# A change to a kernel

A Trainium2 kernel in raw Bass. Each change is traced through the code before it is run; then its result is given, and at the end why.

## The inputs

From the reference program:

~~~python
kernel_name = 'mk_seq_preln_d1_jaxref_r4_f49497'
_drawn_inputs = setup_inputs
def setup_inputs(seed: int=0):
    np.random.seed(seed)
    _w = jnp.asarray
    def _L0_attn_setup():
        import jax, jax.numpy as jnp
        import numpy as np
        D_MODEL = 512
        GN_EPS = 1e-05
        key = jax.random.key(seed)
        ks = jax.random.split(key, 6)
        B, T, D = (4, 512, D_MODEL)
        s = 1.0 / np.sqrt(D)
        return {'x': jax.random.normal(ks[0], (B, T, D), dtype=jnp.float32), 'Wr': jax.random.normal(ks[1], (D, D), dtype=jnp.float32) * s, 'Wk': jax.random.normal(ks[2], (D, D), dtype=jnp.float32) * s, 'Wv': jax.random.normal(ks[3], (D, D), dtype=jnp.float32) * s, 'Wo': jax.random.normal(ks[4], (D, D), dtype=jnp.float32) * s, 'decay': jnp.ones((D,), dtype=jnp.float32) * 0.99, 'gn_weight': jnp.ones((D,), dtype=jnp.float32), 'gn_bias': jnp.zeros((D,), dtype=jnp.float32)}
    _L0_attn_in = _L0_attn_setup()
    def _L0_ffn_setup():
        import jax, jax.numpy as jnp
        import numpy as np
        E = 64
        K = 4
        H = 512
        I = 384
        C = 64
        B, S = (1, 512)
        key = jax.random.key(seed)
        ks = jax.random.split(key, 8)
        sh = 1.0 / np.sqrt(H).astype(np.float32)
        si = 1.0 / np.sqrt(I).astype(np.float32)
        return {'x': jax.random.normal(ks[0], (B, S, H), jnp.float32), 'w_router': jax.random.normal(ks[1], (E, H), jnp.float32) * sh, 'w_gate': jax.random.normal(ks[2], (E, H, I), jnp.float32) * sh, 'w_up': jax.random.normal(ks[3], (E, H, I), jnp.float32) * sh, 'w_down': jax.random.normal(ks[4], (E, I, H), jnp.float32) * si, 'w_sh_gate': jax.random.normal(ks[5], (H, I), jnp.float32) * sh, 'w_sh_up': jax.random.normal(ks[6], (H, I), jnp.float32) * sh, 'w_sh_down': jax.random.normal(ks[7], (I, H), jnp.float32) * si}
    _L0_ffn_in = _L0_ffn_setup()
    _d = {'L0_attn_x': _L0_attn_in['x'], 'L0_attn_Wr': _L0_attn_in['Wr'], 'L0_attn_Wk': _L0_attn_in['Wk'], 'L0_attn_Wv': _L0_attn_in['Wv'], 'L0_attn_Wo': _L0_attn_in['Wo'], 'L0_attn_decay': _L0_attn_in['decay'], 'L0_attn_gn_weight': _L0_attn_in['gn_weight'], 'L0_attn_gn_bias': _L0_attn_in['gn_bias'], 'L0_ffn_w_router': _L0_ffn_in['w_router'], 'L0_ffn_w_gate': _L0_ffn_in['w_gate'], 'L0_ffn_w_up': _L0_ffn_in['w_up'], 'L0_ffn_w_down': _L0_ffn_in['w_down'], 'L0_ffn_w_sh_gate': _L0_ffn_in['w_sh_gate'], 'L0_ffn_w_sh_up': _L0_ffn_in['w_sh_up'], 'L0_ffn_w_sh_down': _L0_ffn_in['w_sh_down']}
    _x0 = _d['L0_attn_x']
    _d['L0_attn_x'] = jax.random.normal(jax.random.fold_in(jax.random.key(seed), 1), (2, 1024, 512), dtype=_x0.dtype)
    del _x0
    return _d
def setup_inputs(seed=0):
    import zlib
    import numpy as np
    out = dict(_drawn_inputs(seed))
    spreads = {'L0_attn_decay': (0.9900000095367432, 0.2),
     'L0_attn_gn_weight': (1.0, 0.2),
     'L0_attn_gn_bias': (0.0, 0.1)}
    factors = {}
    for name, (base, spread) in spreads.items():
        noise = np.random.default_rng([zlib.crc32(name.encode()), seed]).standard_normal(out[name].shape)
        drawn = base * np.exp(spread * noise) if base else spread * noise
        out[name] = jnp.asarray(drawn.astype(out[name].dtype))
    for name, factor in factors.items():
        out[name] = (out[name] * factor).astype(out[name].dtype)
    return out
~~~

## The kernel

This version passes the check below. Parts that the changes do not touch are left out, as marked.

~~~python
import math
from contextlib import ExitStack
import concourse.bass as bass
from concourse import mybir
F32 = mybir.dt.float32
F32R = mybir.dt.float32r
U32 = mybir.dt.uint32
I32 = mybir.dt.int32
BF16 = mybir.dt.bfloat16
F16 = mybir.dt.float16
ALU = mybir.AluOpType
ACT = mybir.ActivationFunctionType
AX = mybir.AxisListType
P = 128
SEQS, T, D = 2, 1024, 512
TOKENS = SEQS * T
KC = D // P
TILES = T // P
HALF = 512
STEPS = KC * T // HALF
E, TOPK, I, C = 64, 4, 384, 64
IC = I // P
ROW = D + E
LN_EPS = 1e-5
SENTINEL, TAKEN = -3.0e38, -3.3e38
NORMS = 2 * TILES + 1
MEMBER = 4096.0
GROUPS = E // 4
MOST = math.log(1e10)
PAIRS = E // 2
W = KC * I
SLOTS = 3
PIECES = 1
FILL = 2 * PIECES * 16
ADD = 16
LEAD = 3
TAIL = 3
SHARED = TOKENS // P - LEAD
LATE = TOKENS // P - LEAD
FIRST = 1
# ... lines 41 to 46 stand in the diff
        def sem(name):
            return ctx.enter_context(nc.semaphore(name))
        def sem2(name):
            return [sem(f"{name}{u}") for u in range(2)]
        bank = [ctx.enter_context(nc.psum_tensor(f"bank{i}", [P, 512], F32)) for i in range(8)]
        ps_r, ps_k, ps_v, ps_t = bank[0:2], bank[2:4], bank[4:6], bank[6:8]
        ps_y, ps_l, ps_mean = [ps_r[0], ps_v[0], ps_r[1], ps_v[1]], ps_k, ps_k[1]
        ps_g, ps_u, ps_xt, ps_ht, ps_d = bank[0:2], bank[2:4], bank[4], bank[5], bank[6:8]
        start = (nc.sbuf_base + 63) // 64 * 64
        top = [start]
        def room(size):
            at = top[0]
            top[0] += size
            return at
        def tile(name, shape, dt=F32, at=None):
            size = 4
            for n in shape[1:]:
                size *= n
            return nc.alloc_sbuf_tensor_at(name, shape, dt, offset=room((size + 31) // 32 * 32) if at is None else at)
        K4 = 4 * T
        ident = tile("ident", [P, P])
        ident_half = tile("ident_half", [P, P], BF16)
        mean_mat = tile("mean_mat", [P, P])
# ... lines 70 to 76 stand in the diff
        wo_at = room(2 * KC * D * 4)
        wo_hi, wo_lo = (tile(f"wo_{n}", [P, KC, D], F32R, at=wo_at + i * KC * D * 4) for i, n in enumerate(("hi", "lo")))
        row_w, row_b = tile("row_w", [P, D]), tile("row_b", [P, D])
        w_at = [room(2 * 3 * W * 4) for _ in range(2)]
        assert 3 * 2 * KC * P == 2 * W
        w_parts = tile("w_parts", [P, KC, 3, 2, KC, P], F32R, at=w_at[0])
        w_hi, w_lo = ([w_parts[:, :, i, side, :, :] for i in range(3)] for side in range(2))
        ring_at = w_at[0] + 16 * K4
        RING = 4
        ring = [tile(f"ring{i}", [P, D], at=ring_at + i * 2048) for i in range(RING)]
        assert ring_at + RING * 2048 <= top[0]
        xhi_at = room(4 * K4)
        x_at = (xhi_at, w_at[0] + 12 * K4)
        x_hi, x_lo = ([tile(f"x_{part}{h}", [P, KC, HALF], F32R, at=x_at[h] + side * 2 * K4) for h in range(2)]
                      for side, part in enumerate(("hi", "lo")))
        scale_at, inv_at, out_at = room(4 * K4), room(4 * K4), room(8 * K4)
        scale, inv = tile("scale", [P, KC, T], at=scale_at), tile("inv", [P, KC, T], at=inv_at)
        out_parts = tile("out_parts", [P, 4, 2, KC, 2 * P], F32R, at=out_at)
        def out_half(side, c, h):
            return out_parts[:, 2 * h:2 * h + 2, side, c, :]
        def out_tile(side, c, i):
# ... lines 98 to 100 left out
        raw = [tile(f"{n}_raw", [P, KC, D], at=out_at + i * 2 * K4) for i, n in enumerate(("wr", "wv", "wk", "wo"))]
# ... lines 102 to 106 left out
        row = tile("row", [P, D], at=st_at)
        pos_i = tile("pos_i", [P, T], I32, at=st_at)
        xin_at, xn_at, xw_at = room(K4), room(K4), room(K4)
        xin = [tile(f"xin{u}", [P, D], at=a) for u, a in enumerate((xin_at, xin_at + 2048, st_at + 2048))]
        xn = [tile(f"xn{u}", [P, D], at=xn_at + u * 2048) for u in range(2)]
        kv = tile("kv", [P, HALF], at=xw_at)
        x2_second = tile("x2_second", [P, TILES, D], at=inv_at)
        x2 = [ring[n % RING] for n in range(TILES)] + [x2_second[:, n, :] for n in range(TILES)]
        xw_spots = [xw_at, xw_at + 2048, vx_at, vx_at + 2048]
        xw_ring = [tile(f"xw_ring{i}", [P, D], at=a) for i, a in enumerate(xw_spots)]
        xw = [xw_ring[n % 4] for n in range(TILES)] + [tile(f"xw{n}", [P, D], at=(xin_at if n < 2 else scale_at) + n * 2048) for n in range(TILES)]
        xwT_ring = [tile(f"xwT{i}", [P, KC, P], at=a) for i, a in enumerate((rx_at, rx_at + 2048, vx_at, vx_at + 2048))]
# ... lines 119 to 155 left out
        assert 4 * ROW * 4 + W * 4 + 2 * 2048 <= 2 * KC * D * 4 + 2 * D * 4
        sg = [tile(f"sg{n}", [P, I], at=None if n < 1 else xw_at) for n in range(2)]
        guT = [tile(f"guT{n}", [P, IC, P], at=None if n < 1 else st_at + 2048) for n in range(2)]
        y, y_low = tile("y", [P, D], F32R, at=ramp_at), tile("y_low", [P, D], F32R, at=logits_at)
        ym = [tile(f"ym{u}", [P, D], at=None if u < 1 else xw_at + I * 4) for u in range(2)]
        same = [tile(f"same{u}", [P, P], F32R) for u in range(2)]
        y_whole = tile("y_whole", [P, D], at=ramp_at)
        y_last = tile("y_last", [P, D], at=logits_at)
        across = tile("across", [P, P], at=logits_at + TILES * (E + 4) * 4)
        other_tok = [tile(f"other_tok{i}", [P, n * C], F16, at=a)
                     for i, (n, a) in enumerate(((16, key_at), (8, wo_at + 2 * KC * D * 4 + 2 * D * 4 - 1024), (8, xw_at + I * 4 + 2048)))]
        last_tok = tile("last_tok", [P, P], F16, at=st_at + 2048 + I * 4)
        late_at = inv_at + (LATE - TILES) * 2048
        yS = tile("yS", [P, 3, D], at=late_at)
# ... lines 170 to 173 left out
        extra = [[tile(f"extra{k}{e}", [P, W], at=a) for e, a in enumerate(places)]
                 for k, places in enumerate(((extra_at, extra_at + W * 4), (xin_at, wo_at + 4 * ROW * 4), (vx_at, extra_at - W * 4)))]
# ... lines 176 to 178 left out
        w_sb = [tile(f"w_sb{n}", [P, 3, 2, W], at=a) for n, a in enumerate(w_at)]
# ... lines 180 to 217 left out
        def batch(j):
            k = j - FIRST
            if k == SHARED - 1:
                return k - 1, k
            return tuple(t for t in (k - 2, k - 1) if t >= 0) if 0 < k < SHARED and k % 2 else ()
        def landed(j, u):
            return (2 * j + 1 + u + sum(len(batch(b)) for b in range(j + u))) * ADD
        def added_in(t):
            return next(j for j in range(GROUPS) if t in batch(j))
        def turned_stores(i):
            return 16 * len(range(i, LATE, 4))
        def need(eng, s, v):
            if v > 0:
                eng.wait_ge(s, v)
        dec_in, vectors_in = sem("dec_in"), sem("vectors_in")
        raw_in = [sem(f"raw_in{i}") for i in range(4)]
        router_in = sem("router_in")
        sh_full = sem("sh_full")
        ident_steps = sem("ident_steps")
        const_ready = sem("const_ready")
        setup = sem("setup")
# ... lines 239 to 245 stand in the diff
        xn_ready = sem("xn_ready")
        xn_turned = sem("xn_turned")
        xhi_ready, xlo_ready = sem("xhi_ready"), sem("xlo_ready")
        r_ready, k_ready, v_ready = sem("r_ready"), sem("k_ready"), sem("v_ready")
        sig_done, vcopy_done = sem("sig_done"), sem("vcopy_done")
        rscaled, vscaled = sem("rscaled"), sem("vscaled")
        kv_done, out_done = sem("kv_done"), sem("out_done")
        dve_seq = sem("dve_seq")
        pool_seq = sem("pool_seq")
        gpart_ready = sem("gpart_ready")
        gmean_ready = sem("gmean_ready")
        stat_done = sem("stat_done")
        outhi_done, outlo_done = sem("outhi_done"), sem("outlo_done")
        row_ready = sem("row_ready")
        xrow_done = sem("xrow_done")
        y_ready = sem("y_ready")
        x2_done, xw_ready = sem("x2_done"), sem("xw_ready")
        xw_turned, xwT_ready = sem("xw_turned"), sem("xwT_ready")
        logit_ready, logit_copied = sem("logit_ready"), sem("logit_copied")
        x2_stored, xw_stored, xwT_stored = ([sem(f"{n}{i}") for i in range(4)] for n in ("x2_stored", "xw_stored", "xwT_stored"))
        mask_ready, diff_ready, wgt_ready = sem("mask_ready"), sem("diff_ready"), sem("wgt_ready")
# ... lines 267 to 283 left out
        same_ready, midx_ready, m_ready = sem2("same_ready"), sem2("midx_ready"), sem2("m_ready")
        pair_tok_ready = sem("pair_tok_ready")
        added = sem("added")
        def xin_place(n):
            if n < TILES and n not in (4, 5):
                i = n % 6
                return ring[i], ring_full[i], 16 * (n // 6 + 1)
            if n < TILES:
                return xin[n % 2], xin_full[n % 2], 16
            i, u = divmod(n - TILES, 3)
            return xin[u], xin_full[u], 16 * (i + 1 + (u < 2))
        def xc_place(n):
            i = n % RING if n < TILES else (n - TILES) // 2
            before = 2 if i < 2 else 1
            return x2[n], ring_full[i], 16 * (before + (n // RING if n < TILES else TILES // RING) + 1)
        def tile_part(x, n):
            h, i = divmod(n % TILES, TILES // 2)
            return x[h][:, :, i * P:(i + 1) * P]
        def outputs(i, c):
            return raw[i][:, :, c * P:(c + 1) * P]
        def x_bank(n):
            return (ps_t[0], ps_t[1], ps_k[1], ps_v[1])[n] if n < 4 else ps_t[n % 2 if n < TILES else 1]
# ... lines 306 to 312 stand in the diff
            def then(self, ins, apart=False):
                self.n += 1
                ins.then_inc(self.s, 1)
                self.eng.wait_ge(self.s, self.base + self.n)
                if apart:
                    self.eng.nop(nofuse=True)
        block = ctx.enter_context(nc.Block())
        @block.sync
        def _(sp):
            def load_x(n, place):
                dst, full, _ = place(n)
                sp.dma_start(dst[:, :], x[n * P:(n + 1) * P, :]).then_inc(full, 16)
            def load_matrix(p, k):
                if k < 2 and p > SLOTS:
                    sp.wait_ge((g_ready, u_ready)[k][p % 2], p // 2 - 1)
                fill_matrix(sp, p, k)
            def load_down(p):
                sp.wait_ge(d_ready[p % 2], p // 2 - 1)
                fill_matrix(sp, p, 2)
            def load_shared_tile(t):
                sp.dma_start(xS[:, t % 2, :, :].rearrange("p c t -> p (c t)"),
                             xt_dram[t]).then_inc(xS_full[t % 2], 16)
            for n in range(2):
                load_x(n, xin_place)
            for n in range(2, 4):
# ... lines 338 to 345 stand in the diff
            sp.dma_start(router_sb[:, :, :], w_router.rearrange("(p c) n -> p c n", c=KC)).then_inc(router_in, 16)
            for n in range(6, TILES + 2):
                sp.wait_ge(xn_ready, n - 6 + 1 if n < TILES else n - TILES + 5)
                load_x(n, xin_place)
            sp.wait_ge(xn_ready, TILES)
            for n in range(RING):
                load_x(n, xc_place)
            sp.wait_ge(out_done, STEPS)
            load_x(TILES + 2, xin_place)
            for n in range(RING, TILES):
                sp.wait_ge(xn_ready, TILES + n - RING + 1)
                load_x(TILES + n - 1, xin_place)
                sp.wait_ge(x2_stored[n % RING], 16)
                sp.wait_ge(xw_ready, n - RING + 1)
                load_x(n, xc_place)
            sp.wait_ge(xn_ready, 2 * TILES - 3)
            load_x(2 * TILES - 1, xin_place)
            def load_second_rows(c):
                n = TILES + 2 * c
                sp.wait_ge(vscaled, STEPS + KC + c + 1)
                sp.dma_start(x2_second[:, 2 * c:2 * c + 2, :],
# ... lines 367 to 373 left out
            for k, w in enumerate((sh_gate, sh_up, sh_down)):
# ... lines 375 to 409 left out
            for i, (p, n) in enumerate(((0, 16), (16, 8), (24, 8))):
# ... lines 411 to 429 left out
        def _(pool):
# ... lines 431 to 438 left out
            def powers(count):
                for _ in range(count):
                    n = norms[0]
                    pool.wait_ge(var_ready, n + 1)
                    pool.tensor_tensor(rstd[n % 4][:, :], var_eps[n % 4][:, :], minus_half[:, :],
                                       ALU.pow).then_inc(rstd_ready, 1)
                    norms[0] += 1
            powers(1)
            pool.memset(mean_mat[:, :], 1.0 / P)
            pool.memset(ones[:, :], 1.0).then_inc(const_ready, 1)
            powers(3)
            def low(i, c):
                pool.wait_ge(hi_ready[i], c + 1)
                pool.tensor_tensor(w_lo[i][:, c, :, :], outputs(i, c), w_hi[i][:, c, :, :].bitcast(F32),
                                   ALU.subtract).then_inc(lo_ready[i], 1)
            pool.wait_ge(xn_ready, 4)
            low(0, 0)
            low(0, 1)
            low(2, 0)
            low(2, 1)
            low(0, 2)
            low(2, 2)
# ... lines 461 to 467 stand in the diff
                t = slice(h * HALF, (h + 1) * HALF)
                pool.wait_ge(vcopy_done, s + 1)
                if b == 0:
                    pool.wait_ge(inv_made, c + 1)
                pool.tensor_tensor(v_sb[u][:, :], v_sb[u][:, :], inv[:, c, t], ALU.mult).then_inc(vscaled, 1)
                pool.wait_ge(sig_done, s + 1)
                pool.tensor_tensor(r_sb[u][:, :], r_sb[u][:, :], scale[:, c, t], ALU.mult).then_inc(rscaled, 1)
            def out_low(s):
                u, c, h = s % 2, s % KC, s % STEPS // KC
                pool.wait_ge(outhi_done, s + 1)
                pool.tensor_tensor(out_half(1, c, h), by_quarter(r_sb[u][:, :]), out_half(0, c, h).bitcast(F32),
                                   ALU.subtract).then_inc(outlo_done, 1)
            def add_row(n):
                b = n // TILES
                _, full, value = xc_place(n)
                pool.wait_ge(row_ready, b + 1)
                pool.wait_ge(full, value)
                pool.tensor_tensor(x2[n][:, :], x2[n][:, :], row[:, :], ALU.add).then_inc(xrow_done, 1)
            def mask_weights(b):
                pool.wait_ge(exp_done, b + 1)
                pool.wait_ge(mask_ready, 2 * (b + 1))
                pool.tensor_tensor(wgt[:, :, :], wgt[:, :, :], mask[:, :, :], ALU.mult).then_inc(masked, 1)
            def scale_weights(b):
                pool.wait_ge(sums_ready, b + 1)
                pool.tensor_tensor(wgt[:, :, :], wgt[:, :, :], wsum[:, :, :].to_broadcast([P, TILES, E]),
                                   ALU.mult).then_inc(wgt_ready, 1)
            def shift_x():
                u = norms[0] % 4
                i, turned = divmod(norms[0] - TILES - 2, 2)
                if i >= 2:
                    pool.wait_ge(*((xn_ready, TILES + i) if turned else (xw_ready, i - 1)))
                powers(1)
                pool.wait_ge(rstd_ready, norms[0])
                pool.tensor_tensor(shift[u][:, :], neg_mean[u][:, :], rstd[u][:, :], ALU.mult).then_inc(shift_ready, 1)
            def store_weights(b):
                pool.wait_ge(wgt_ready, b + 1)
                pool.dma_start(xw_dram[b * T:(b + 1) * T, D:ROW].rearrange("(i p) e -> p i e", p=P),
                               wgt[:, :, :]).then_inc(wgt_stored, 16)
# ... lines 506 to 512 stand in the diff
                    pool.tensor_copy(ident_half[:, :], ident[:, :])
                    pool.iota(ramp[:, :], pattern=[[-1, HALF]], base=TOKENS, channel_multiplier=0,
                              allow_small_or_imprecise_dtypes=True).then_inc(const_ready, 1)
                if s:
                    out_low(s - 1)
            out_low(STEPS - 1)
            powers(2)
            add_row(0)
            add_row(1)
            for i in range(TILES):
                shift_x()
                if i + 1 < TILES:
                    shift_x()
                if i + 2 < TILES:
                    add_row(i + 2)
            for s in range(STEPS, 2 * STEPS):
                scale_step(s)
                if s > STEPS:
                    out_low(s - 1)
                if s == STEPS + 2:
                    mask_weights(0)
# ... lines 534 to 537 left out
            powers(1)
            add_row(TILES)
            add_row(TILES + 1)
            for n in range(TILES, 2 * TILES):
                powers(1)
# ... lines 543 to 591 left out
        def _(act):
            def turned_x(n):
                act.wait_ge(xn_turned, n + 1)
                if n == TILES:
                    act.wait_ge(k_ready, STEPS)
                act.activation(tile_part(x_hi, n), x_bank(n)[:, :].rearrange("p (c t) -> p c t", c=KC),
                               ACT.Copy).then_inc(xhi_ready, 1)
            def step(s):
# ... lines 600 to 614 left out
                act.activation(v_sb[u][:, :], ps_v[u][:, :], ACT.Copy).then_inc(vcopy_done, 1)
            def out_high(s):
# ... lines 617 to 623 left out
                act.activation(out_half(0, c, h), by_quarter(r_sb[u][:, :]), ACT.Copy).then_inc(outhi_done, 1)
            def norm_x(n, m):
# ... lines 626 to 628 left out
                act.activation(xn[n % 2][:, :], xin_place(n)[0][:, :], ACT.Identity, scale=rstd[u][:, :],
                               bias=shift[u][:, :]).then_inc(xn_ready, 1)
            def norm_xw(n):
# ... lines 632 to 636 left out
                act.activation(xw[n][:, :], x2[n][:, :], ACT.Identity, scale=rstd[u][:, :],
                               bias=shift[u][:, :]).then_inc(xw_ready, 1)
            def turned_xw(n):
# ... lines 640 to 649 left out
                act.activation(xwT[n][:, :, :], ps_t[n % 2 if b else 0][:, :].rearrange("p (c t) -> p c t", c=KC),
                               ACT.Copy).then_inc(xwT_ready, 1)
            def store_residual(n):
                act.wait_ge(x2_done, n + 1)
                act.dma_start(out[n * P:(n + 1) * P, :], x2[n][:, :]).then_inc(x2_stored[n % 4], 16)
            def store_normed(n):
                act.wait_ge(xw_ready, n + 1)
                act.dma_start(xw_dram[n * P:(n + 1) * P, 0:D], xw[n][:, :]).then_inc(xw_stored[n % 4], 16)
            def store_late(t):
                act.wait_ge(yS_ready, t + 1)
                act.dma_start(out[(LATE + t) * P:(LATE + t + 1) * P, :], x2[LATE + t][:, :]).then_inc(late_stored, 16)
            def store_turned(n):
                act.wait_ge(xwT_ready, n + 1)
                act.dma_start(xt_dram[n], xwT[n][:, :, :].rearrange("p c t -> p (c t)")).then_inc(xwT_stored[n % 4], 16)
            def take_logits(n):
                act.wait_ge(logit_ready, n + 1)
                if n == TILES:
                    act.wait_ge(mask_ready, 2)
                act.activation(logits[:, n % TILES, 0:E], ps_l[n % 2][:, 0:E], ACT.Copy).then_inc(logit_copied, 1)
            def exponentials(b):
                act.wait_ge(diff_ready, 2 * (b + 1))
                act.activation(wgt[:, :, :], wgt[:, :, :], ACT.Exp).then_inc(exp_done, 1)
            def output_weights():
# ... lines 673 to 679 stand in the diff
            act.activation(dec[:, 1, :], dec[:, 0, :], ACT.Sigmoid).then_inc(setup, 1)
            def high(i, c):
                act.wait_ge(raw_in[i], 16)
                act.activation(w_hi[i][:, c, :, :], outputs(i, c), ACT.Copy).then_inc(hi_ready[i], 1)
            act.wait_ge(setup, 2)
            act.activation(dec[:, 3, :], dec[:, 2, :], ACT.Ln).then_inc(setup, 1)
            turned_x(0)
            high(0, 0)
            turned_x(1)
            turned_x(2)
            turned_x(3)
            high(1, 0)
            high(0, 1)
            high(2, 0)
            high(1, 1)
            high(2, 1)
            for c in range(2, KC):
                for i in range(3):
                    high(i, c)
            act.wait_ge(setup, 3)
            act.wait_ge(const_ready, 1)
# ... lines 701 to 718 stand in the diff
            turned_x(TILES)
            norm_x(TILES + 1, 1)
            norm_xw(0)
            for i in range(TILES):
                store_residual(i)
                store_normed(i)
                turned_xw(i)
                store_turned(i)
                if i + 1 < TILES:
                    turned_x(TILES + 1 + i)
                    norm_xw(i + 1)
                if i + 2 < TILES:
                    norm_x(TILES + 2 + i, 3 + 2 * i)
                if i:
                    take_logits(i - 1)
            take_logits(TILES - 1)
            for s in range(STEPS, 2 * STEPS):
                step(s)
                if s > STEPS:
                    out_high(s - 1)
                if s == STEPS + 1:
# ... lines 740 to 758 left out
            def turned_tokens(j, u):
                act.wait_ge(xg_turned[u], j + 1)
                need(act, u_ready[1 - u], j + u)
                act.activation(xT[:, :, :], ps_xt[:, :].rearrange("p (c t) -> p c t", c=KC),
                               ACT.Copy).then_inc(xT_ready[u], 1)
# ... lines 764 to 786 left out
            def shared_out(t):
# ... lines 788 to 793 left out
                act.activation(yS[:, t % 3, :], ps_d[1][:, :], ACT.Copy).then_inc(yS_ready, 1)
            def pair_out(j, u):
# ... lines 796 to 799 left out
                act.activation(y_to, pair_bank(j, u)[:, :], ACT.Copy, scale=wcol[j % 3][u][:, :]).then_inc(y_out[u], 1)
# ... lines 801 to 826 left out
            def shared_turn_copy(t):
                act.wait_ge(gu_turned[2], t + 1)
                need(act, d_ready[2], t)
                act.activation(guT[1][:, :, :], ps_xt[:, 0:I].rearrange("p (c t) -> p c t", c=IC),
                               ACT.Copy).then_inc(guT_ready[2], 1)
# ... lines 832 to 845 left out
        def _(dve):
# ... lines 847 to 867 left out
            def x_stats(n):
                x_tile, full, value = xin_place(n)
                dve.wait_ge(full, value)
                row_stats(x_tile, shifted=n > TILES)
            def x_norm(n):
                if n >= 4:
                    dve.wait_ge(xn_turned, n - 1)
                normalise(xin_place(n)[0], xn_place(n)).then_inc(xn_ready, 1)
# ... lines 876 to 881 left out
            def step(s):
# ... lines 883 to 885 left out
                dve.tensor_tensor(kv[:, :], ps_k[u][:, :], v_sb[u][:, :], ALU.mult).then_inc(kv_done, 1)
                dve.wait_ge(kv_done, s + 1)
                seq.then(dve.tensor_tensor_scan(state[u][:, :], ones[:, :].to_broadcast([P, HALF]), kv[:, :],
                                                0.0 if h == 0 else carry[:, c:c + 1], ALU.mult, ALU.add))
                if h == 0:
                    seq.then(dve.tensor_copy(carry[:, c:c + 1], state[u][:, HALF - 1:HALF]))
                dve.wait_ge(rscaled, s + 1)
                dve.tensor_tensor(r_sb[u][:, :], state[u][:, :], r_sb[u][:, :], ALU.mult).then_inc(out_done, 1)
                dve.wait_ge(out_done, s + 1)
                dve.bn_stats(gstats[:, s % STEPS, :], r_sb[u][:, :]).then_inc(stat_done, 1)
            def partition_mean(b):
                dve.wait_ge(stat_done, (b + 1) * STEPS)
                dve.nop(nofuse=True)
                dve.bn_aggr(gmv[:, :], gstats[:, :, :].rearrange("p a b -> p (a b)")).then_inc(gpart_ready, 1)
            def partition_variance(b):
                dve.wait_ge(gmean_ready, 2 * b + 1)
                dve.wait_ge(gpart_ready, 2 * b + 1)
                seq.then(dve.tensor_copy(gtmp[:, 0:1], ps_mean[:, 0:1]))
                seq.then(dve.tensor_tensor(gtmp[:, 1:2], gmv[:, 0:1], gtmp[:, 0:1], ALU.subtract))
                dve.scalar_tensor_tensor(out=gtmp[:, 2:3], in0=gtmp[:, 1:2], scalar=gtmp[:, 1:2], in1=gmv[:, 1:2],
                                         op0=ALU.mult, op1=ALU.add).then_inc(gpart_ready, 1)
            def sequence_variance(b):
                dve.wait_ge(gmean_ready, 2 * b + 2)
                give_variance(ps_mean[:, 1:2])
            def sequence_row(b):
# ... lines 911 to 917 stand in the diff
                dve.wait_ge(y_ready, n + 1)
                dve.wait_ge(xrow_done, n + 1)
                dve.scalar_tensor_tensor(out=x2[n][:, :], in0=ps_y[n % 4][:, :], scalar=grstd[:, :], in1=x2[n][:, :],
                                         op0=ALU.mult, op1=ALU.add).then_inc(x2_done, 1)
                dve.wait_ge(x2_done, n + 1)
                row_stats(x2[n], shifted=n < TILES)
            def second_norm(n):
                normalise(x2[n], xw[n]).then_inc(xw_ready, 1)
            def pick(b, h):
                tiles = slice(h * TILES // 2, (h + 1) * TILES // 2)
                dve.wait_ge(logit_copied, b * TILES + tiles.stop)
                for i in range(tiles.start, tiles.stop):
                    dve.max(top8[:, i, :], logits[:, i, 0:E]).then_inc(dve_seq, 1)
                    seq.n += 1
                dve.wait_ge(dve_seq, seq.n)
                seq.then(dve.tensor_copy(pick8[:, tiles, 0:TOPK], top8[:, tiles, 0:TOPK]))
                dve.wait_ge(xn_turned, 2 * TILES)
                need(dve, wgt_stored, 16 * b)
                dve.tensor_tensor(wgt[:, tiles, :], logits[:, tiles, 0:E],
                                  top8[:, tiles, 0:1].to_broadcast([P, TILES // 2, E]), ALU.subtract).then_inc(diff_ready, 1)
                dve.wait_ge(diff_ready, 2 * b + h + 1)
# ... lines 939 to 944 left out
            def make_keys(b):
                dve.wait_ge(mask_turned, 2 * (b + 1))
                dve.scalar_tensor_tensor(out=key[:, 0:HALF], in0=ps_t[0][:, :], scalar=MEMBER, in1=ramp[:, :],
# ... lines 948 to 965 left out
            x_stats(0)
            dve.wait_ge(setup, 1)
            dve.tensor_scalar(dec[:, 2, :], dec[:, 1, :], 1e-7, None, ALU.max).then_inc(setup, 1)
            for n in range(1, 4):
                x_stats(n)
                x_norm(n - 1)
            x_norm(3)
            for n in range(4):
                x_low(n)
            for c in range(KC):
                dve.wait_ge(hi_ready[1], c + 1)
                dve.tensor_tensor(w_lo[1][:, c, :, :], outputs(1, c), w_hi[1][:, c, :, :].bitcast(F32),
                                  ALU.subtract).then_inc(lo_ready[1], 1)
            dve.wait_ge(setup, 3)
            seq.then(dve.tensor_scalar(dec[:, 4, :], dec[:, 3, :], -1.0, None, ALU.mult))
            def exponents(c):
                dve.tensor_scalar(inv[:, c, :], pos_i[:, :], dec[:, 4, c:c + 1], MOST,
                                  ALU.mult, ALU.min).then_inc(power_ready, 1)
            exponents(0)
            exponents(1)
            for n in (4, 5):
                x_stats(n)
            for n in (4, 5):
                x_norm(n)
# ... lines 990 to 1010 stand in the diff
            partition_mean(0)
            x_stats(TILES)
            partition_variance(0)
            x_norm(TILES)
            sequence_variance(0)
            sequence_row(0)
            x_low(TILES)
            residual(0)
            x_stats(TILES + 1)
            for i in range(TILES):
                norms[1] += 1
                if i + 1 < TILES:
                    norms[1] += 1
                    residual(i + 1)
                    if i + 2 < TILES:
                        x_stats(TILES + 2 + i)
                if i + 1 < TILES:
                    x_low(TILES + 1 + i)
            dve.wait_ge(const_ready, 3)
            seq.then(dve.tensor_scalar(ramp[E:P, :], ramp[E:P, :], -float(HALF), None, ALU.add))
            for s in range(STEPS, 2 * STEPS):
# ... lines 1032 to 1143 left out
            def columns(j, u):
                k = D + 2 * j + u
# ... lines 1146 to 1165 left out
                if shared:
                    turn_copy(j, 1)
                    low_part(j, 0)
                else:
                    turn_copy(j, 1)
                merged_out(j, 0)
                same_tokens(j, 1)
            for j in range(GROUPS):
                group(j)
            merged_out(GROUPS - 1, 1)
        @block.tensor
        def _(pe):
            def turn_x(n):
                pe.wait_ge(xn_ready, n + 1)
                if n == 5:
                    pe.wait_ge(rows_copied, 1)
                if n >= 4:
                    pe.wait_ge(xlo_ready, n - 1 if n < TILES else n)
                for c in range(KC):
                    ins = pe.transpose(x_bank(n)[:, c * P:(c + 1) * P], chunk(xn_place(n)[:, :], c), ident[:, :])
                ins.then_inc(xn_turned, 1)
# ... lines 1187 to 1197 stand in the diff
                    pe.wait_ge(x2_done, KC + 1 + i)
                    need(pe, (sig_done, vcopy_done)[i], STEPS - 1)
                parts = []
                for k in range(KC):
                    hi, lo = w_hi[i][:, 0, k, :], w_lo[i][:, 0, k, :]
                    parts += [(hi, x_hi[0][:, k, :]), (hi, x_lo[0][:, k, :]), (lo, x_hi[0][:, k, :])]
                size = len(parts) // 2
                for n in range(half * size, (half + 1) * size):
                    w, xp = parts[n]
                    ins = pe.matmul((ps_r, ps_v)[i][0][:, :], w, xp, start=(n == 0), stop=(n == 2 * size - 1))
                if half:
                    ins.then_inc((r_ready, v_ready)[i], 1)
            def step(s):
                u, c, h = s % 2, s % KC, s % STEPS // KC
                if s == STEPS:
                    pe.wait_ge(logit_copied, TILES - 1)
                if s == STEPS + 1:
                    pe.wait_ge(x2_done, TILES)
                    pe.wait_ge(logit_copied, TILES)
                if s == 0:
                    pe.wait_ge(xhi_ready, TILES // 2)
                elif s % STEPS in (0, KC):
                    pe.wait_ge(xlo_ready, s // STEPS * TILES + (h + 1) * TILES // 2)
                for i, (ps, free, ready) in enumerate(((ps_r, sig_done, r_ready), (ps_v, vcopy_done, v_ready),
                                                       (ps_k, kv_done, k_ready))):
                    if s == STEPS and i < 2:
                        continue
                    if s < KC:
                        pe.wait_ge(hi_ready[i], s + 1)
# ... lines 1227 to 1234 stand in the diff
                        parts += [(hi, x_hi[h][:, k, :]), (hi, x_lo[h][:, k, :]), (lo, x_hi[h][:, k, :])]
                    if s == 0:
                        parts = parts[0::3] + parts[2::3] + parts[1::3]
                    for n, (w, xp) in enumerate(parts):
                        if s == 0 and n == KC:
                            pe.wait_ge(lo_ready[i], 1)
                        if s == 0 and n == 2 * KC:
                            pe.wait_ge(xlo_ready, TILES // 2)
                        ins = pe.matmul(ps[u][:, :], w, xp, start=(n == 0), stop=(n == len(parts) - 1))
                    ins.then_inc(ready, 1)
            def average(b, n):
                pe.wait_ge(gpart_ready, 2 * b + n + 1)
                pe.matmul(ps_mean[:, n:n + 1], mean_mat[:, :], gmv[:, 0:1] if n == 0 else gtmp[:, 2:3],
                          start=True, stop=True).then_inc(gmean_ready, 1)
            def project(n):
                i, b = n % TILES, n // TILES
                if i in (0, 4):
                    pe.wait_ge(outlo_done, b * STEPS + (KC if i == 0 else STEPS))
                if i < 4:
                    pe.wait_ge((sig_done, vcopy_done)[i % 2], (b + 1) * STEPS - 1 + i // 2)
                if i >= 4:
                    pe.wait_ge(x2_done, n - 3)
                parts = []
                for c in range(KC):
                    hi, lo = out_tile(0, c, i), out_tile(1, c, i)
                    parts += [(hi, wo_hi[:, c, :]), (hi, wo_lo[:, c, :]), (lo, wo_hi[:, c, :])]
                for m, (o, w) in enumerate(parts):
                    ins = pe.matmul(ps_y[n % 4][:, :], o, w, start=(m == 0), stop=(m == len(parts) - 1))
                ins.then_inc(y_ready, 1)
            def turn_xw(n):
# ... lines 1265 to 1273 left out
                for c in range(KC):
                    ins = pe.transpose(ps_t[bank_n][:, c * P:(c + 1) * P], chunk(xw[n][:, :], c), ident[:, :])
# ... lines 1276 to 1286 left out
            def turn_masks(b, h):
# ... lines 1288 to 1291 left out
                for i in range(TILES // 2):
                    ins = pe.matmul(ps_t[0][h * E:(h + 1) * E, i * P:(i + 1) * P], mask[:, h * (TILES // 2) + i, :],
# ... lines 1294 to 1311 left out
            for s in range(STEPS):
# ... lines 1313 to 1315 left out
                for n in turned_after(s):
# ... lines 1317 to 1354 left out
            def late_product(t, w, chunks=range(KC)):
                ps, ready = ((ps_g[1], g_ready[2]), (ps_u[1], u_ready[2]))[w]
                need(pe, (sg_ready, gu_ready)[w][2], t)
                for c in chunks:
                    ins = pe.matmul(ps[:, 0:I], xwT[LATE + t][:, c, :], sh_gu[w][:, c, :],
# ... lines 1360 to 1379 left out
            def turn_late(t, ps):
                pe.wait_ge(gu_ready[2], t + 1)
                need(pe, guT_ready[2], t)
                for c in range(IC):
                    ins = pe.transpose(ps[:, c * P:(c + 1) * P], sg[1][:, c * P:(c + 1) * P], ident[:, :])
# ... lines 1385 to 1399 left out
            def turn_tokens(j, u):
                pe.wait_ge(xg_full[j % 2][u], 16 * (j // 2 + 1))
                need(pe, xT_ready[1 - u], j + u)
                for c in range(KC):
                    ins = pe.transpose(ps_xt[:, c * P:(c + 1) * P], chunk(xg[j % 2][u][:, 0:D], c), ident[:, :])
# ... lines 1405 to 1444 left out
            def gate_and_up(j, u):
                pe.wait_ge(xT_ready[u], j + 1)
                for k, (ps, ready) in enumerate(((ps_g[0], g_ready[u]), (ps_u[0], u_ready[u]))):
                    weights_in(2 * j + u, k)
                    need(pe, (sg_ready, gu_ready)[k][1 - u], j + u)
                    for c in range(KC):
                        for e in range(2):
                            ins = pe.matmul(ps[e * C:(e + 1) * C, 0:I], xT[:, c, e * C:(e + 1) * C],
# ... lines 1453 to 1511 left out
def kernel(**inputs):
# ... lines 1513 to 1518 left out
    for name in _ARGS:
# ... lines 1520 to 1526 left out
        args.append(nc.dram_tensor(f"in_{name}", a.shape, _mybir.dt.from_np(a.dtype), kind="ExternalInput").ap())
    shape = inputs["L0_attn_x"].shape
    out = nc.dram_tensor("out_dram", (shape[0] * shape[1], shape[2]), F32, kind="ExternalOutput").ap()
# ... lines 1530 to 1532 left out
~~~

## The check

Each version is built for the chip and then run in the instruction-level simulator with its race detector on. The run must end, and the outputs must be finite and agree with the reference within bounds. A version can fail by a data race, a semaphore race, a deadlock, NaN or inf, wrong values, a read of memory that it has not written, or a refusal by the build. The simulator fills memory that was never written with NaN and refuses most reads of bytes that still belong to an earlier tile.

## Change 1, to the kernel above

~~~diff
--- before.py
+++ after.py
@@ -41,6 +41,7 @@
 def moe_block(nc, x, wr, wk, wv, wo, decay, gn_w, gn_b, w_router, w_gate, w_up, w_down,
               sh_gate, sh_up, sh_down, out):
     xw_dram = nc.dram_tensor("xw_dram", [TOKENS, ROW], F32, kind="Internal").ap()
+    rows_dram = nc.dram_tensor("rows_dram", [2, D], F32, kind="Internal").ap()
     xt_dram = nc.dram_tensor("xt_dram", [TOKENS // P, P, D], F32, kind="Internal").ap()
     tok_dram = nc.dram_tensor("tok_dram", [E, C], F16, kind="Internal").ap()
     with ExitStack() as ctx:
@@ -70,7 +71,7 @@
         ones = tile("ones", [P, 1])
         minus_half = tile("minus_half", [P, 1])
         dec = tile("dec", [P, 5, KC])
-        gnw_sb, gnb_sb = tile("gnw_sb", [P, KC]), tile("gnb_sb", [P, KC])
+        vectors = tile("vectors", [P, 2, KC])
         ramp_at = room(HALF * 4)
         ramp = tile("ramp", [P, HALF], at=ramp_at)
         router_sb = tile("router_sb", [P, KC, E])
@@ -239,7 +240,7 @@
         power_ready, inv_made = sem("power_ready"), sem("inv_made")
         hi_ready, lo_ready = ([sem(f"{n}_ready_{m}") for m in "rvk"] for n in ("hi", "lo"))
         wo_hi_ready, wo_lo_ready = sem("wo_hi_ready"), sem("wo_lo_ready")
-        rows_ready, rows_copied = sem("rows_ready"), sem("rows_copied")
+        rows_ready, rows_copied, rows_stored, rows_in = sem("rows_ready"), sem("rows_copied"), sem("rows_stored"), sem("rows_in")
         xin_full, ring_full = [sem(f"xin_full{u}") for u in range(3)], [sem(f"ring_full{i}") for i in range(RING)]
         var_ready, rstd_ready = sem("var_ready"), sem("rstd_ready")
         shift_ready = sem("shift_ready")
@@ -306,7 +307,7 @@
         def xn_place(n):
             return xw_ring[n - 2] if n in (2, 3) else xn[n % 2]
         def turned_after(s):
-            return {0: (4,), 1: (5,), 2: (6, 7)}.get(s, ())
+            return {1: (4, 5), 2: (6, 7)}.get(s, ())
         class Steps:
             def __init__(self, eng, s):
                 self.eng, self.s, self.base, self.n = eng, s, 0, 0
@@ -338,8 +339,8 @@
                 load_x(n, xin_place)
             for i, w in enumerate((wr, wv, wk)):
                 sp.dma_start(raw[i][:, :, :], w.rearrange("(p c) n -> p c n", c=KC)).then_inc(raw_in[i], 16)
-            sp.dma_start(gnw_sb[:, :], gn_w.rearrange("(c p) -> p c", p=P), allow_slow_non_contiguous=True).then_inc(vectors_in, 16)
-            sp.dma_start(gnb_sb[:, :], gn_b.rearrange("(c p) -> p c", p=P), allow_slow_non_contiguous=True).then_inc(vectors_in, 16)
+            sp.dma_start(vectors[:, 0, :], gn_w.rearrange("(c p) -> p c", p=P), allow_slow_non_contiguous=True).then_inc(vectors_in, 16)
+            sp.dma_start(vectors[:, 1, :], gn_b.rearrange("(c p) -> p c", p=P), allow_slow_non_contiguous=True).then_inc(vectors_in, 16)
             sp.dma_start(raw[3][:, :, :], wo.rearrange("(c p) n -> p c n", p=P)).then_inc(raw_in[3], 16)
             for n in range(4, 6):
                 load_x(n, xin_place)
@@ -461,7 +462,7 @@
             powers(2)
             low(0, 3)
             low(2, 3)
-            powers(1)
+            powers(2)
             def scale_step(s):
                 u, b, c = s % 2, s // STEPS, s % KC
                 h = s % STEPS // KC
@@ -506,7 +507,6 @@
             for s in range(STEPS):
                 scale_step(s)
                 if s == 1:
-                    powers(1)
                     pool.memset(logits[:, :, E:], SENTINEL)
                     pool.memset(pick8[:, :, TOPK:], SENTINEL)
                     pool.wait_ge(ident_steps, 2)
@@ -673,7 +673,7 @@
                 act.wait_ge(vectors_in, 16 * 2)
                 act.wait_ge(raw_in[3], 16)
                 for c in range(KC):
-                    act.activation(wo_hi[:, c, :], raw[3][:, c, :], ACT.Copy, scale=gnw_sb[:, c:c + 1]).then_inc(wo_hi_ready, 1)
+                    act.activation(wo_hi[:, c, :], raw[3][:, c, :], ACT.Copy, scale=vectors[:, 0, c:c + 1]).then_inc(wo_hi_ready, 1)
             act.dma_start(dec[:, 0, :], decay.rearrange("(c p) -> p c", p=P),
                           allow_slow_non_contiguous=True).then_inc(dec_in, 16)
             act.wait_ge(dec_in, 16)
@@ -701,18 +701,26 @@
             for c in range(KC):
                 act.activation(scale[:, c, :], pos_i[:, :], ACT.Exp, scale=dec[:, 3, c:c + 1]).then_inc(setup, 1)
             act.wait_ge(rows_ready, 1)
-            act.activation(row_w[:, :], ps_t[1][:, :], ACT.Copy).then_inc(rows_copied, 1)
+            act.activation(row[0:2, :], ps_t[1][0:2, :], ACT.Copy).then_inc(rows_copied, 1)
             for c in range(KC):
                 act.wait_ge(power_ready, c + 1)
                 act.activation(inv[:, c, :], inv[:, c, :], ACT.Exp).then_inc(inv_made, 1)
-            act.wait_ge(rows_ready, 2)
-            act.activation(row_b[:, :], ps_k[1][:, :], ACT.Copy).then_inc(rows_copied, 1)
+            act.wait_ge(rows_copied, 1)
+            act.dma_start(rows_dram, row[0:2, :]).then_inc(rows_stored, 16)
             for s in range(STEPS):
                 step(s)
+                if s == 1:
+                    for n in turned_after(s):
+                        turned_x(n)
                 if s:
                     out_high(s - 1)
-                for n in turned_after(s):
-                    turned_x(n)
+                if s == 2:
+                    for n in turned_after(s):
+                        turned_x(n)
+                if s == 3:
+                    act.wait_ge(rows_stored, 16)
+                    for r, rows_of_all in enumerate((row_w, row_b)):
+                        act.dma_start(rows_of_all[:, :], rows_dram[r:r + 1, :].to_broadcast([P, D])).then_inc(rows_in, 16)
                 if s == 0:
                     output_weights()
             out_high(STEPS - 1)
@@ -911,7 +919,7 @@
                 seq.then(dve.tensor_copy(grstd[:, :], take_power()[:, :]))
                 seq.then(dve.tensor_tensor(grow[:, :], gtmp[:, 0:1], grstd[:, :], ALU.mult))
                 if b == 0:
-                    dve.wait_ge(rows_copied, 2)
+                    dve.wait_ge(rows_in, 16 * 2)
                 seq.then(dve.tensor_scalar(row[:, :], row_w[:, :], grow[:, :], None, ALU.mult))
                 dve.tensor_tensor(row[:, :], row_b[:, :], row[:, :], ALU.subtract).then_inc(row_ready, 1)
             def residual(n):
@@ -990,21 +998,21 @@
             exponents(2)
             exponents(3)
             x_stats(6)
+            x_stats(7)
             x_norm(6)
+            x_norm(7)
             dve.wait_ge(const_ready, 2)
             for s in range(STEPS):
                 if s in (3, 4):
                     for c in (2 * s - 6, 2 * s - 5):
                         dve.wait_ge(wo_hi_ready, c + 1)
-                        dve.scalar_tensor_tensor(out=wo_lo[:, c, :], in0=raw[3][:, c, :], scalar=gnw_sb[:, c:c + 1],
+                        dve.scalar_tensor_tensor(out=wo_lo[:, c, :], in0=raw[3][:, c, :], scalar=vectors[:, 0, c:c + 1],
                                                  in1=wo_hi[:, c, :].bitcast(F32), op0=ALU.mult,
                                                  op1=ALU.subtract).then_inc(wo_lo_ready, 1)
                 step(s)
                 if s == 0:
-                    x_stats(7)
                     x_low(4)
                     x_low(5)
-                    x_norm(7)
                 elif s == 2:
                     x_low(6)
                     x_low(7)
@@ -1187,11 +1195,10 @@
             def output_rows():
                 pe.wait_ge(vectors_in, 16 * 2)
                 pe.wait_ge(raw_in[3], 16)
-                for ps, vector in ((ps_t[1], gnw_sb), (ps_k[1], gnb_sb)):
-                    for c in range(KC):
-                        ins = pe.matmul(ps[:, :], vector[:, c:c + 1].to_broadcast([P, P]), raw[3][:, c, :],
-                                        start=(c == 0), stop=(c == KC - 1))
-                    ins.then_inc(rows_ready, 1)
+                for c in range(KC):
+                    ins = pe.matmul(ps_t[1][0:2, :], vectors[:, :, c], raw[3][:, c, :],
+                                    start=(c == 0), stop=(c == KC - 1))
+                ins.then_inc(rows_ready, 1)
             def first_of_second(i, half):
                 if half == 0:
                     pe.wait_ge(xlo_ready, TILES + TILES // 2)
@@ -1227,8 +1234,6 @@
                     if 0 < s < KC:
                         pe.wait_ge(lo_ready[i], s + 1)
                     need(pe, free, s - 1)
-                    if s == 1 and i == 2:
-                        pe.wait_ge(rows_copied, 2)
                     parts = []
                     for k in range(KC):
                         hi, lo = w_hi[i][:, c, k, :], w_lo[i][:, c, k, :]
~~~

### Trace

1. The hunks, in order.
 - A new `rows_dram` [2, D].
 - `gnw_sb` and `gnb_sb` become `vectors` [P, 2, KC]. The loads and scale operands are renamed.
 - New semaphores `rows_stored` and `rows_in`.
 - `turned_after` becomes {1: (4, 5), 2: (6, 7)}.
 - Pool runs `powers(2)` before its loop and drops the `powers(1)` at s == 1.
 - ACT copies `ps_t[1][0:2]` into `row[0:2, :]`, stores it to `rows_dram`, waits at s == 3 and broadcasts it into `row_w` and `row_b`. Its turned copies move.
 - DVE waits `rows_in` 32 and does `x_stats(7)` and `x_norm(7)` before its loop.
 - PE makes one two-row product in `ps_t[1]` and drops the `ps_k[1]` product and its `rows_copied` 2 wait.

2. `vectors`: two loads write `vectors[:, 0, :]` and `vectors[:, 1, :]`, 16 each on `vectors_in`. ACT and PE wait for 32. DVE reads it after `wo_hi_ready`, which ACT raises after its own wait for 32. The bytes are 2 * 4 * 4 = 32 per partition, where two padded 32-byte tiles stood. This closes.

3. The product: `vectors[:, :, c]` is a stationary operand of 128 partitions by 2 columns with step 4, and the moving operand is `raw[3][:, c, :]`, 512 columns. The output is 2 partitions of one 2 KiB bank. Start is set at c = 0, and c = 1..3 accumulate. Row 0 is gn_w @ Wo and row 1 is gn_b @ Wo, the same sums as before. Both operands are fp32. The operand form is legal.

4. Can the new turn order deadlock? DVE now runs `x_norm(6)` and `x_norm(7)` before step 0, waiting for `xn_turned` 5 and 6. PE raises those in `turn_x(4)` and `turn_x(5)`, after its step 1. PE step 1 has `need(pe, free, 0)`, which is no wait, and `hi_ready` and `lo_ready` of 2, all raised before DVE's loop. `turn_x(5)` waits `rows_copied` 1, which ACT raises before its loop, and `xlo_ready` 4, already met. So DVE is released without its own step 0.

5. ACT at s = 1: `step(1)`, `turned_x(4)`, `turned_x(5)`, then `out_high(0)`, which needs DVE's step 0. DVE then reaches `x_low(4)` and `x_low(5)` with `xhi_ready` available. At s = 2, `out_high(1)` needs `out_done` 2, from DVE step 1 after those lows. PE's `turn_x(6)` waits `xlo_ready` 5 and `turn_x(7)` waits 6, both met by then. DVE's `x_low(6)` follows its step 2, as ACT's copies follow `out_high(1)`. No cycle in the printed lines.

6. Pool powers: 1 + 3 + 2 + 2 = 8 before its loop, formerly 7 plus 1. The eighth waits `var_ready` 8, from `x_stats(7)`, which now stands ahead of `x_norm(6)`. `x_stats(7)` uses `ring[1]` at value 32, and SP loads it after `xn_ready` 2. `xn[1]` is rewritten for tile 7 only after `xn_turned` 6. This closes.

7. `ps_k[1]`: the removed wait guarded the second product, which no longer exists. PE's step 1 follows step 0's `xlo_ready` 4, so `x_bank(2)` is free. This closes.

8. The new destination `row[0:2, :]`: whose bytes are these? `row = tile("row", [P, D], at=st_at)` and `pos_i = tile("pos_i", [P, T], I32, at=st_at)`. `row` covers bytes 0 to 2047 from `st_at`, and `pos_i` covers 0 to 4095. On partitions 0 and 1 the ACT copy overwrites `pos_i` columns 0 to 511.

9. Who still reads `pos_i`? ACT reads it in the four `scale` exponentials, ahead of the copy. DVE reads it too: `exponents(c)` is `dve.tensor_scalar(inv[:, c, :], pos_i[:, :], ...)` for c = 0..3, raising `power_ready`. Does ACT wait for `power_ready` 4 before writing `row`? No: the copy follows `act.wait_ge(rows_ready, 1)`, and the `power_ready` waits are in the loop after it.

10. Does another chain order the copy after `exponents(3)`? ACT has waited `setup` 3 and `const_ready` 1. `setup` 3 precedes the exponents on DVE, because DVE itself waits for it. `rows_ready` needs `vectors_in`, `raw_in[3]` and PE's queue. The exact call place of `output_rows` is in left-out lines, but it must precede `turn_x(5)`, which waits for `rows_copied`. The printed PE waits up to there are `hi_ready` and `lo_ready` up to 2, `xlo_ready` 4, and at the latest `xn_ready` 5 or 6.

11. On DVE the order is `exponents(0)`, `exponents(1)`, stats 4 and 5, norms 4 and 5, then `exponents(2)`, `exponents(3)`. Even `xn_ready` 6 comes before c = 2. Pool's `lo_ready` 2 comes from `low(0, 1)` and `low(2, 1)`, ahead of the powers that wait for tile 4. So nothing printed makes `exponents(2)` and `exponents(3)` finish before ACT's write. The old copy went to `row_w`, which has its own room, so it did not have this hazard. DVE reads and ACT writes the same bytes unordered.

12. A second look at the store `act.dma_start(rows_dram, row[0:2, :])`: its `rows_copied` wait covers the read of the copy. Completion is awaited only on ACT at s == 3. If `state` lies at `st_at`, DVE's step 0 scan could write while the store reads; the `state` tile's line is left out, so this stays open. The broadcasts follow `rows_stored` 16, and DVE's `rows_in` 32 covers both, which closes those.

13. Weighing: the arithmetic, operands and turn order hold. The `row` over `pos_i` overlap is a write-after-read hazard with no ordering path in the printed waits, and does not depend on which side wins in a given run. If ACT wins, `inv` on two partitions would also be wrong, but the race is met first. The forecast is a data race between ACT's copy into `row[0:2, :]` and DVE's reads of `pos_i`.

Verdict before the run: it fails with a data race (chance of passing: 7 in 100).

### Result

The version failed with a data race.

~~~text
RaceCondition: Single-core race (core 0)
WRITE(row_85) without proper synchronization with prior op READ(pos_i_86) which is DVE instruction #28, but this WRITE is only synchronized with DVE instructions through #22.
Prior Instruction I-2274 : DVE TensorScalarPtr out=[dt.float32@inv_72_set+1024:[[4096, 128], [1, 1024]]] in=[dt.int32@pos_i_86_set:[[1024, 128], [1, 1024]], dt.float32@dec_54_set+17:[[20, 128], [1, 1]], 23.025850929940457] op0=AluOpType.mult reverse0=False op1=AluOpType.min reverse1=False apply_transpose=False is_tensor_scalar_addr=False is_scalar_tensor_tensor=False is_tensor_tensor_scan=False negate_second_output=False  update:S[power_ready]++1
Current Instruction I-1365 : ACT Activation wait:S[rows_ready]>=1 out=[dt.float32@row_85_set:[[512, 2], [1, 512]]] in=[dt.float32@bank7_set:[[512, 2], [1, 512]], 0, 1, 0] func=ActivationFunctionType.Copy  update:S[rows_copied]++1
~~~

## Trying a fix

Steps 8 to 11 found this fault. The message's WRITE is the `row[0:2, :]` copy; its READ, DVE #28, is `exponents(1)` (`inv` +1024, scalar `dec` +17), while ACT is synchronised only through #22. `row_w` has its own room and supplies separate bytes until the broadcast.

~~~diff
--- before.py
+++ after.py
@@ -702,10 +702,10 @@
                 act.activation(scale[:, c, :], pos_i[:, :], ACT.Exp, scale=dec[:, 3, c:c + 1]).then_inc(setup, 1)
             act.wait_ge(rows_ready, 1)
-            act.activation(row[0:2, :], ps_t[1][0:2, :], ACT.Copy).then_inc(rows_copied, 1)
+            act.activation(row_w[0:2, :], ps_t[1][0:2, :], ACT.Copy).then_inc(rows_copied, 1)
             for c in range(KC):
                 act.wait_ge(power_ready, c + 1)
                 act.activation(inv[:, c, :], inv[:, c, :], ACT.Exp).then_inc(inv_made, 1)
             act.wait_ge(rows_copied, 1)
-            act.dma_start(rows_dram, row[0:2, :]).then_inc(rows_stored, 16)
+            act.dma_start(rows_dram, row_w[0:2, :]).then_inc(rows_stored, 16)
             for s in range(STEPS):
                 step(s)
~~~

The staging copy no longer touches `pos_i`, nor a `state` tile that likely shares `st_at`, so the open point of step 12 should close too. The broadcast rewrites `row_w` only after ACT has waited for `rows_stored` 16, hence after the store's read. No space or count is added. A fault in the reordered turns, hidden by the first stop, is the remaining risk; a pass is likely. Chance of passing: 84 in 100.

The patched version passed the check.

The pass confirms that staging in `row_w` removes the conflict; the patched version was not run on a chip. The patch cures the fault and gives up no overlap and no part of the change. By the printed code `row_b[0:2, :]` should serve as well. That a `state` tile shares `st_at` is a guess at a left-out line, marked likely, and no run tested it. The store's new source was not tested apart from the copy's new destination.

## Why change 1 failed

The deciding rule comes from the code and the message: a write to bytes that another engine reads needs a wait that orders the two. Before the change, the copy's target had bytes that `pos_i` did not share, so it needed no such wait. A chip could meet the same fault (not run). The Trainium skill's architecture page calls unsynchronised access to the same memory a real hazard. If ACT won, `inv` on partitions 0 and 1 would be built in part from float bits read as int32.

The trace in hindsight. The forecast was right. Steps 8 and 9 decided it. Step 11 is narrower than the fault: it names `exponents(2)` and `exponents(3)`, while `exponents(1)`, DVE #28, was unordered too, and so was `exponents(0)` just before it, since ACT was synchronised only through #22. Step 10 rests on the left-out call place of `output_rows`, and its list of PE waits omits `xhi_ready` 4. The turn order in steps 4 and 5 rests partly on PE's left-out loop; the patched version keeps that order and passed, so the deadlock doubt is settled. Step 12's doubt about the store reading `row` stays untested, and the patched version does not have it, since it stores from `row_w`.

To carry over. When a change redirects a write into a tile placed with `at=`, list every tile whose bytes overlap the written ones, whether or not it starts at the same offset. For each read or write of those bytes, by the same engine, another engine or a DMA, find the waits that order it against the new write. If it must come first, they must stand before the new write, not after it.
